# A change to a kernel

A Trainium2 kernel in raw Bass. Each change is traced through the code before it is run; then its result is given, and at the end why.

## The inputs

From the reference program:

~~~python
kernel_name = 'mk_cond_seq_d2_seqx_r2_d04e05'
~~~

The reference program's inputs, by name, type and shape:

~~~text
x: float32 [2, 2048, 512]
itok_B_34_63: int32 [2]
fside_Bx16xSxS_0: float32 [2, 16, 2048, 2048]
condB_theta: float32 [2]
condB_phi: float32 [2]
mask_Bx1xSxS_bk0: bool [2, 1, 2048, 2048]
L0_cond_W_ada: float32 [512, 1024]
L0_cond_b_ada: float32 [1024]
L0_cond_Wq: float32 [512, 512]
L0_cond_bq: float32 [512]
L0_cond_Wk: float32 [512, 512]
L0_cond_bk: float32 [512]
L0_cond_Wv: float32 [512, 512]
L0_cond_bv: float32 [512]
L0_cond_Wo: float32 [512, 512]
L0_cond_bo: float32 [512]
L0_cond_W1: float32 [512, 2048]
L0_cond_b1: float32 [2048]
L0_cond_W2: float32 [2048, 512]
L0_cond_b2: float32 [512]
L0_cond_g2: float32 [512]
L0_cond_beta2: float32 [512]
~~~

## The kernel

This version passes the check below. Parts that the changes do not touch are left out, as marked.

~~~python
import math
from contextlib import ExitStack
import numpy as np
import concourse.bass as bass
from concourse import mybir
F32 = mybir.dt.float32
F32R = mybir.dt.float32r
BF16 = mybir.dt.bfloat16
U8 = mybir.dt.uint8
I32 = mybir.dt.int32
ALU = mybir.AluOpType
ACT = mybir.ActivationFunctionType
AXIS_X = mybir.AxisListType.X
P = 128
B, S, D, F = 2, 2048, 512, 2048
H = 16
DH = D // H
DB = D // P
FB = F // P
TOK = 512
QT = TOK // P
# ... lines 22 to 26 left out
R = 2 * QT
TRIPS = B * S // (R * P) * H
# ... lines 29 to 35 left out
def chain(eng, sem, base):
    count = [0]
    def link(ins):
        count[0] += 1
        ins.then_inc(sem, 1)
        eng.wait_ge(sem, base + count[0])
    link.count = count
    return link
def phase_a(nc, sem, x, timestep, mask, theta, phi, W_ada, b_ada, Wq, bq, Wk, bk, Wv, bv, freqs,
            q_rows, k_rows, v_heads, xm_scratch, pen_scratch, ident, trig):
    with ExitStack() as ctx:
        def sb(name, shape, dt=F32):
            return ctx.enter_context(nc.sbuf_tensor(name, shape, dt))
# ... lines 49 to 71 left out
        std = sb("std", [P, QT])
        rstd = sb("rstd", [P, QT])
# ... lines 74 to 119 left out
        LN_LINKS, PART_LINKS = 4, 2 * DB
# ... lines 121 to 128 left out
        def _(pool):
            nc.gpsimd.memset(ident[:], 0.0).then_inc(const_ready, 1)
# ... lines 131 to 134 left out
        def _(sp):
            def row(v, n):
                return v.rearrange("(o n) -> o n", o=1).to_broadcast([P, n])
            sp.dma_start(freq[:], freqs.rearrange("(c p) -> p c", p=P), allow_slow_non_contiguous=True).then_inc(angles_in, 16)
            sp.dma_start(t_int[:], row(timestep, B)).then_inc(angles_in, 16)
            sp.dma_start(angle[:, 8:10], row(theta, B)).then_inc(angles_in, 16)
            sp.dma_start(angle[:, 10:12], row(phi, B)).then_inc(angles_in, 16)
            sp.dma_start(v_out[:], Wk.rearrange("(c p) n -> p c n", p=P)).then_inc(wk_in, 16)
            sp.dma_start(b_ada_all[:], row(b_ada, 2 * D)).then_inc(b_ada_in, 16)
# ... lines 144 to 147 left out
            sp.dma_start(bv_all[:], row(bv, D)).then_inc(bv_in, 16)
            sp.sem_inc(pen_stored, 16)
            for i in range(4):
                sp.sem_inc(stored[i], 16)
# ... lines 152 to 155 left out
            def tile(u):
                b, s = u // NS, u % NS
                for g in range(NG):
# ... lines 159 to 169 left out
                    if g < 2 * DB:
                        to = k_rows if g < DB else q_rows
                        parts = (part_hi, part_lo, part_lo, part_hi) if g < DB else (part_hi, part_lo, part_hi, part_lo)
# ... lines 173 to 175 left out
                    else:
                        sp.dma_start(v_heads[bass.ds(b * H, H), :, bass.ds((s * QT + i) * DH, DH)].rearrange("h p d -> p h d"),
                                     v_out[:, i, :].rearrange("p (h d) -> p h d", h=H)).then_inc(stored[i], 16)
# ... lines 179 to 187 left out
        def _(act):
            def load_x(u):
                act.dma_start(xin[:], x[bass.ds(u, 1)].rearrange("u (t p) n -> p (u t) n", p=P)).then_inc(x_in, 16)
            def load_mask(u):
                act.dma_start(mask_in[:], mask[bass.ds(u, 1)].rearrange("u (t p) n -> p (u t) n", p=P)).then_inc(mask_ld, 16)
            def permute(w, loaded):
                nc.scalar.copy(w[:].rearrange("p c (i d h) -> p (c i) d h", d=DH, h=4),
                               loaded.rearrange("p c (i h d) -> p (c i) d h", d=DH, h=4)).then_inc(by_dim_ready, 1)
            def spread(v):
                act.wait_ge(var_ready, v + 1)
                nc.scalar.activation(std[:], mean_var[:, :, 1], ACT.Sqrt, bias=eps_a[:]).then_inc(std_ready, 1)
            def copy_turned(v):
                for c in range(DB):
# ... lines 201 to 206 left out
                    nc.scalar.copy(xT[:, c, :], bankT[c][:]).then_inc(xt_ready, 1)
# ... lines 208 to 215 left out
            nc.scalar.copy(exact[:, 0, 0:P].rearrange("p (d h) -> p d h", h=4), by_dim(ident[:])).then_inc(by_dim_ready, 1)
            act.wait_ge(angles_ready, 1)
            nc.scalar.activation(trig[:], angle[:], ACT.Sin).then_inc(sines_ready, 1)
            act.wait_ge(sines_ready, 1)
            nc.scalar.activation(emb_sig[:], trig[:, 0:8], ACT.Sigmoid).then_inc(sines_ready, 1)
# ... lines 221 to 248 left out
        def _(dve):
            link = chain(dve, a_chain, 0)
# ... lines 251 to 274 left out
            nc.vector.tensor_copy(emb_wide[:], emb_act[:].rearrange("p (c o) -> p c o", o=1).to_broadcast([P, 8, P])).then_inc(emb_ready, 1)
# ... lines 276 to 278 left out
            def normalise(v, piece):
# ... lines 280 to 304 left out
                if piece == 5:
# ... lines 306 to 308 left out
                    dve.sem_inc(ln_chain, 1)
# ... lines 310 to 313 left out
            def modulation(b):
                dve.wait_ge(ada_ready, 2 * b + (1 if b == 0 else 2))
                nc.vector.scalar_tensor_tensor(out=scale1[:, b, :], in0=bankG[2 * b][:], scalar=1.0,
                                               in1=b_ada_all[:, 0:D], op0=ALU.add, op1=ALU.add).then_inc(ada_used, 1)
                dve.wait_ge(ada_ready, 2 * b + (2 if b == 0 else 3))
                nc.vector.tensor_tensor(shift[:, b, :], bankG[2 * b + 1][:], b_ada_all[:, D:2 * D], ALU.add).then_inc(ada_used, 1)
# ... lines 320 to 329 left out
            dve.sem_inc(proj_used, 4)
            dve.wait_ge(ada_used, 5)
            dve.wait_ge(bv_in, 16)
            def tile(u):
                link = chain(dve, part_chain, u * PART_LINKS)
                for g in range(NG):
# ... lines 336 to 338 left out
                    if g < 2 * DB:
                        bias, scale = (bias_col[:, 0], 1.0) if g < DB else (bias_col[:, 1], QSCALE)
                        nc.vector.tensor_scalar(exact[:, g % 2, :], bankG[i][:], bias[:, i:i + 1], scale, ALU.add, ALU.mult).then_inc(proj_used, 1)
# ... lines 342 to 344 left out
                    else:
                        nc.vector.tensor_tensor(v_out[:, i, :], bankG[i][:], bv_all[:], ALU.add).then_inc(proj_used, 1)
# ... lines 347 to 352 left out
        def _(pe):
# ... lines 354 to 391 left out
            pe.sem_inc(xt_psum, 4)
# ... lines 393 to 398 left out
                tile(u)
            tile(NU - 1)
class Programs:
    def __init__(self, sync, gpsimd, scalar, vector, tensor, left=None):
        self.sync, self.gpsimd, self.scalar, self.vector, self.tensor = sync, gpsimd, scalar, vector, tensor
# ... lines 404 to 414 stand in the diff
    CH = 2
    CW = S // CH
    N = 512
    QR = KB // 4
    PE_MASKED = 192
    POOL_MASKED = S - PE_MASKED
    GROUPS = B * S // (R * P)
    NT = TRIPS * R
    UNITS = TRIPS * 2
    assert QR * P == N
    def sb(name, shape, dt=F32):
        return ctx.enter_context(nc.sbuf_tensor(name, shape, dt))
    ring = sb("ring", [P, R, S])
    values = sb("values", [P, 2, KB, DH])
    penb = sb("penb", [P, R, S], BF16)
    probT = sb("probT", [P, 2, KB, TOK])
    low_part = sb("low_part", [P, R])
    low = sb("low", [P, R])
    ctxp = sb("ctxp", [P, TOK])
    identb = sb("identb", [P, P], BF16)
    with ExitStack() as rounded:
        keys = rounded.enter_context(nc.sbuf_tensor("keys", [P, 2, S], F32R))
        queries = rounded.enter_context(nc.sbuf_tensor("queries", [P, 2, TOK], F32R))
# ... lines 438 to 442 left out
    bias_in = [sem(f"bias_in{i}") for i in range(R)]
    pen_in = [sem(f"pen_in{i}") for i in range(R)]
# ... lines 445 to 448 left out
    masked = sem("masked")
    scored = sem("scored")
    added = sem("added")
    low_kept = sem("low_kept")
    exp_done = sem("exp_done")
    turned = sem("turned")
    out_act = sem("out_act")
    out_dve = sem("out_dve")
    pv_done = sem("pv_done")
    ctx_copied = sem("ctx_copied")
    ctx_stored = sem("ctx_stored")
    SCORED0, TURNED0, PV0 = 2 * R * CH, 4 * R, 2
    def turn_bank(t, n):
        return bankT[(0, 1, 2, 0)[n] if t % 2 == 0 else (2, 1, 0, 2)[n]]
    def sync(sp):
        def of_head(rows, b, h):
            group, member = b * DB + h // 4, h % 4
            return rows[bass.ds(group, 1)].rearrange("o (r m) n -> (o m) r n", m=4)[bass.ds(member, 1)].rearrange("o r n -> (o r) n")
        def load_head(b, pair, h, first):
            it = (b * (GROUPS // B) + pair) * H + h
            for j in range(R):
                i, hh, qt = it * R + j, j // QT, j % QT
                sp.wait_ge(turned, i * 4 + 4)
                sp.dma_start(ring[:, j, :], side[bass.ds(b * H + h, 1), bass.ds((pair * R + j) * P, P), :].rearrange("o q k -> (o q) k")).then_inc(bias_in[j], 16)
                if first:
                    sp.dma_start(penb[:, j, :], pen_scratch[bass.ds(b * NS + pair * 2 + hh, 1), :, qt * S:(qt + 1) * S].rearrange("o p n -> (o p) n")).then_inc(pen_in[j], 16)
                if j == 0:
                    sp.wait_ge(scored, it * R * CH + R * CH)
                    sp.dma_start(keys[:, bass.ds(it % 2, 1), :].rearrange("p o n -> p (o n)").bitcast(F32),
                                 of_head(k_rows, b, h)).then_inc(k_in, 16)
                if qt == 0:
                    sp.wait_ge(scored, it * R * CH + (R + QT * (1 + hh)) * CH)
                    sp.dma_start(queries[:, hh, :].bitcast(F32),
                                 of_head(q_rows, b, h)[:, bass.ds((pair * 2 + hh) * TOK, TOK)]).then_inc(q_in[hh], 16)
        with sp.Fori(0, B) as b:
            with sp.Fori(0, GROUPS // B) as pair:
                load_head(b, pair, 0, True)
                with sp.Fori(1, H) as h:
                    load_head(b, pair, h, False)
    def gpsimd(pool):
        with pool.Fori(0, GROUPS) as g:
            with pool.Fori(0, H) as h:
                for j in range(R):
                    pool.wait_ge(bias_in[j], (g * H + h) * 16 + 16)
                    pool.wait_ge(pen_in[j], g * 16 + 16)
                    nc.gpsimd.tensor_tensor(ring[:, j, 0:POOL_MASKED], ring[:, j, 0:POOL_MASKED], penb[:, j, 0:POOL_MASKED], ALU.add).then_inc(masked, 1)
    def known(v):
        return isinstance(v, int)
    def live(number, count):
        return not known(number) or 0 <= number < count
    def need(eng, s, v):
        if not known(v) or v > 0:
            eng.wait_ge(s, v)
    def trips(eng, step, after):
        for j in range(R):
            step(0, j)
# ... lines 505 to 510 stand in the diff
    def closing(it, j):
        return it * 2 - 2 if j < QT else it * 2 - 1
    def column(all_tiles, it, j):
        if known(it):
            return all_tiles[:, it, j:j + 1]
        return all_tiles[:, bass.ds(it, 1), j:j + 1].rearrange("p o n -> p (o n)")
    def vector(dve, after):
        nc.vector.tensor_copy(identb[:], ident[:]).then_inc(identb_ready, 1)
        def copy_quarter(it, j, n, lag):
            t, k = it * R + j - lag, (j - lag) % R
            hh, q = k // QT, k % QT
            if live(t, NT):
                dve.wait_ge(turned, TURNED0 + t * 4 + n + 1)
                if q == 0 and n == 2:
                    dve.wait_ge(pv_done, PV0 - 1 + (it * 2 if j == 2 else it * 2 + 1))
                nc.vector.tensor_copy(probT[:, hh, QR * n:QR * (n + 1), q * P:(q + 1) * P],
                                      turn_bank(k, n)[:].rearrange("p (c q) -> p c q", c=QR)).then_inc(out_dve, 1)
        def add(it, j, c):
            i = it * R + j
            if live(i, NT):
                dve.wait_ge(scored, SCORED0 + i * CH + c + 1)
                if c == 0:
                    dve.wait_ge(masked, i + 1)
                else:
                    dve.wait_ge(added, i * CH + c)
# ... lines 536 to 539 left out
                nc.vector.tensor_tensor_reduce(out=at, in0=scores[c][:], in1=at, scale=-1.0,
                                               scalar=low_part[:, j:j + 1] if c else -MASKED,
                                               op0=ALU.add, op1=ALU.min,
                                               accum_out=low[:, j:j + 1] if c else low_part[:, j:j + 1]).then_inc(added, 1)
# ... lines 544 to 549 left out
    def scalar(act, after):
        def load_values(it, hh):
            batch, h = it // (TRIPS // B), it % H
            act.dma_start(values[:, hh, :, :].rearrange("p k d -> p (k d)"),
                          v_heads[bass.ds(batch * H + h, 1)].rearrange("o p n -> (o p) n")).then_inc(v_in[hh], 16)
        act.sem_inc(ctx_stored, 16)
        load_values(0, 0)
        load_values(0, 1)
        def step(it, j):
            i = it * R + j
            if live(i - 1, NT):
                k, trip = (j - 1) % R, it if j else it - 1
                act.wait_ge(added, i * CH)
                if j == 0:
                    nc.scalar.copy(low_all[:, bass.ds(trip, 1), :].rearrange("p o n -> p (o n)"), low[:]).then_inc(low_kept, 1)
                nc.scalar.activation(ring[:, k, :], ring[:, k, :], ACT.Exp, bias=low[:, k:k + 1], scale=-1.0,
                                     accum_out=column(sums_all, trip, k)).then_inc(exp_done, 1)
            if live(i - 2, NT):
                k = (j - 2) % R
                hh, q = k // QT, k % QT
                for n in (0, 1):
                    act.wait_ge(turned, TURNED0 + (i - 2) * 4 + n + 1)
                    if q == 0 and n == 0:
                        act.wait_ge(pv_done, PV0 - 1 + (it * 2 if j == 2 else it * 2 + 1))
                    nc.scalar.copy(probT[:, hh, QR * n:QR * (n + 1), q * P:(q + 1) * P],
                                   turn_bank(k, n)[:].rearrange("p (c q) -> p c q", c=QR)).then_inc(out_act, 1)
            unit, hh = closing(it, j), 0 if j < QT else 1
            if j % QT == 1 and live(unit, UNITS):
                act.wait_ge(pv_done, PV0 + unit + 1)
                act.wait_ge(ctx_stored, unit * 16 + 16)
                nc.scalar.copy(ctxp[:], bank_ctx[:]).then_inc(ctx_copied, 1)
                if not known(it) or it < TRIPS:
                    load_values(it, hh)
# ... lines 583 to 589 stand in the diff
        pe.sem_inc(scored, SCORED0)
        pe.sem_inc(turned, TURNED0)
        pe.sem_inc(pv_done, PV0)
        pe.wait_ge(identb_ready, 1)
        def score(it, j, c):
            i, hh, q = it * R + j, j // QT, j % QT
            if live(i, NT):
                if j == 0 and c == 0:
                    pe.wait_ge(k_in, it * 16 + 16)
                if q == 0 and c == 0:
                    pe.wait_ge(q_in[hh], it * 16 + 16)
                need(pe, added, i * CH + c - 1)
            for n in range(CW // N):
                if n == CW // N - 1:
                    free_before_turn(it, j, c)
                if live(i, NT):
                    last = nc.tensor.matmul(scores[c][:, n * N:(n + 1) * N], queries[:, hh, q * P:(q + 1) * P],
                                            keys[:, bass.ds(it % 2, 1), c * CW + n * N:c * CW + (n + 1) * N].rearrange("p o n -> p (o n)"),
                                            start=True, stop=not (c == CH - 1 and n == CW // N - 1))
            if live(i, NT):
                if c == CH - 1:
                    pe.wait_ge(pen_in[j], (it // H) * 16 + 16)
                    last = nc.tensor.matmul(scores[c][:, CW - PE_MASKED:CW], identb[:], penb[:, j, POOL_MASKED:S],
                                            start=False, stop=True)
                last.then_inc(scored, 1)
        def free_before_turn(it, j, c):
            t = it * R + j - 2
            if live(t, NT):
                if c == 0:
                    pe.wait_ge(exp_done, t + 1)
                else:
                    need(pe, out_dve, t * 2 - 1)
        def turn(it, j, n):
# ... lines 623 to 636 left out
            if live(t, NT):
                last.then_inc(turned, 1)
# ... lines 639 to 641 left out
        def copied_before_weigh(it, j):
            n, unit, hh = weighed(it, j)
            if live(unit, UNITS):
                pe.wait_ge(out_act if n < 2 else out_dve, (unit * QT + QT - 1) * 2 + n % 2 + 1)
        def weigh(it, j):
            n, unit, hh = weighed(it, j)
            if live(unit, UNITS) and n == 0:
                pe.wait_ge(v_in[hh], it * 16 if j == 2 else it * 16 + 16)
                need(pe, ctx_copied, unit)
            for c in range(4):
                if live(unit, UNITS):
                    last = nc.tensor.matmul(bank_ctx[DH * c:DH * (c + 1), :], values[:, hh, QR * n + c, :],
                                            probT[:, hh, QR * n + c, :], start=(n == 0), stop=(n == 3))
            if live(unit, UNITS) and n == 3:
                last.then_inc(pv_done, 1)
# ... lines 657 to 659 left out
            turn(it, j, 0)
            turn(it, j, 1)
            weigh(it, j)
            turn(it, j, 2)
            turn(it, j, 3)
# ... lines 665 to 672 stand in the diff
        return ctx.enter_context(nc.sbuf_tensor(name, shape, dt))
    def f32(place):
        return place if place.dtype == F32 else place.bitcast(F32)
    def places(block, first, count):
        return f32(block[:, first:first + count, :]).rearrange("p r n -> p (r n)")
    ring, penb = left.ring, left.penb
    w1 = ring[:, 0:4, :]
    w2 = places(ring, 4, 4).rearrange("p (f n) -> p f n", n=D)
# ... lines 681 to 690 stand in the diff
    hn = early[:, 3 * DB * TOK:4 * DB * TOK].rearrange("p (t n) -> p t n", n=D)
    hT = late_half[:, 0:2 * DB * TOK].rearrange("p (a c n) -> p a c n", a=2, n=TOK)
    hidden = late_half[:, 2 * DB * TOK:3 * DB * TOK].rearrange("p (f n) -> p f n", n=TOK)
    y = late_half[:, 3 * DB * TOK:4 * DB * TOK].rearrange("p (t n) -> p t n", n=D)
    spare = f32(left.keys[:, 1, :])
    gate = spare[:, 0:2 * TOK].rearrange("p (a n) -> p a n", n=TOK)
    rot_a = spare[:, 2 * TOK:4 * TOK].rearrange("p (a n) -> p a n", n=D)
    rot_b = left.values[:].rearrange("p a k d -> p (a k d)").rearrange("p (a n) -> p a n", n=D)
    b1_col = sb("b1_col", [P, FB])
    b1_scaled = sb("b1_scaled", [P, FB])
# ... lines 701 to 708 stand in the diff
    rstd = sb("rstd_c", [P, QT])
    acc = [bank[:] for bank in left.bankT] + [left.bank_ctx[:]]
# ... lines 711 to 726 stand in the diff
    first_chain, first_var, first_std, first_hn = sem("first_chain"), sem("first_var"), sem("first_std"), sem("first_hn")
    c_chain = sem("c_chain")
    c_var, c_std = sem("c_var"), sem("c_std")
    hn_ready = sem("hn_ready")
    h_turned = sem("h_turned")
    hT_ready = sem("hT_ready")
# ... lines 733 to 737 left out
    rotated = sem("rotated")
    y_ready = sem("y_ready")
    y_stored = [sem(f"y_stored{i}") for i in range(2)]
    def need(eng, s, v):
        if not isinstance(v, int) or v > 0:
# ... lines 743 to 753 stand in the diff
            front(1, f)
        for f in range(FB + 2):
            ffn(1, f)
            front(2, f)
            late(0, f)
# ... lines 759 to 770 left out
    def sync(sp):
        def row(v):
            return v.rearrange("(o n) -> o n", o=1).to_broadcast([P, D])
        def after_scores(j):
            sp.wait_ge(left.scored, left.SCORED0 + (LAST + j + 1) * CH)
            sp.wait_ge(left.masked, LAST + j + 1)
# ... lines 777 to 785 stand in the diff
            sp.dma_start(w1[:, c, :], W1[c * P:(c + 1) * P, :]).then_inc(w1_in, 16)
        def load_w2(c):
            sp.dma_start(w2[:, 4 * c:4 * c + 4, :], W2.rearrange("(c p) n -> p c n", p=P)[:, 4 * c:4 * c + 4, :]).then_inc(w2_in, 16)
        sp.dma_start(b1_col[:], b1.rearrange("(c p) -> p c", p=P), allow_slow_non_contiguous=True).then_inc(vec_in, 16)
        sp.wait_ge(left.scored, left.SCORED0 + LAST * CH)
        sp.dma_start(wo, Wo.rearrange("(c p) n -> p c n", p=P)).then_inc(wo_in, 16)
        sp.wait_ge(left.ctx_stored, 16 + 2 * H * 16)
        after_scores(1)
        load_parts(first_parts[0], 0, 0, first_ld[0])
        after_turns(0)
# ... lines 796 to 802 stand in the diff
        load_xm(0)
        for c in (2, 3):
# ... lines 805 to 826 stand in the diff
        def add_parts(place, v, c):
# ... lines 828 to 836 stand in the diff
            pool.wait_ge(y_ready, u * QT + t + 1)
            pool.dma_start(out[bass.ds(u, 1), t * P:(t + 1) * P, :].rearrange("o p n -> (o p) n"),
                           rot_a[:, t % 2, :]).then_inc(y_stored[t % 2], 16)
# ... lines 840 to 855 stand in the diff
        for u in (NU - 2, NU - 1):
            for t in range(QT):
# ... lines 858 to 876 stand in the diff
        for c in range(DB):
# ... lines 878 to 885 stand in the diff
            if FB - DB <= f < FB:
                c = f - (FB - DB)
                act.wait_ge(h_turned, v * DB + c + 1)
                nc.scalar.copy(hT[:, bass.ds(v % 2, 1), c, :].rearrange("p o n -> p (o n)"), fore[c % 2]).then_inc(hT_ready, 1)
        def ffn(u, f):
            if isinstance(u, int) and u == 0 and f == 0:
                act.wait_ge(consts_ready, 1)
            if f < FB:
                act.wait_ge(up_done, u * FB + f + 1)
                act.wait_ge(hid_ready, u * FB + f + 3)
# ... lines 896 to 911 stand in the diff
                ins.then_inc(first_chain, 1)
                dve.wait_ge(first_chain, count[0])
# ... lines 914 to 939 stand in the diff
                dve.wait_ge(x2_ready, t + 1)
                dve.nop(nofuse=True)
                link(nc.vector.bn_stats(stats[:, t, :], x2[:, 0, t, :]))
                dve.nop(nofuse=True)
                nc.vector.bn_aggr(mean_var[:, t, :], stats[:, t, :]).then_inc(first_var, 1)
                dve.wait_ge(first_std, t + 1)
                link(nc.vector.reciprocal(rstd[:, t:t + 1], std[:, t:t + 1]))
                link(nc.vector.tensor_scalar(hn[:, t, :], x2[:, 0, t, :], mean_var[:, t, 0:1], rstd[:, t:t + 1], ALU.subtract, ALU.mult))
                link(nc.vector.tensor_tensor(hn[:, t, :], hn[:, t, :], g2_all, ALU.mult))
                nc.vector.tensor_tensor(hn[:, t, :], hn[:, t, :], beta2_all, ALU.add).then_inc(first_hn, 1)
            for t in range(QT):
                last = nc.vector.tensor_tensor(x2[:, 0, t, :], x2[:, 0, t, :], b2_all, ALU.add)
            link(last)
        def front(v, f):
            def link(ins, n):
# ... lines 955 to 974 stand in the diff
                nc.vector.tensor_tensor(x2_v[:, t, :], fore[t % 2], xm_in[:, t, :], ALU.add).then_inc(x2_ready, 1)
            if f == 9:
                dve.wait_ge(x2_ready, v * QT + QT)
# ... lines 978 to 999 stand in the diff
            if f == 12:
                for t in range(QT):
                    last = nc.vector.tensor_tensor(x2_v[:, t, :], x2_v[:, t, :], b2_all, ALU.add)
                link(last, LINKS)
        def ffn(u, f):
            if f < FB:
                dve.wait_ge(gate_ready, u * FB + f + 1)
                dve.wait_ge(down_done, u * FB + f + 1)
                nc.vector.scalar_tensor_tensor(out=hidden[:, f % 4, :], in0=up[f % 2], scalar=b1_col[:, f:f + 1],
                                               in1=gate[:, f % 2, :], op0=ALU.add, op1=ALU.mult).then_inc(hid_ready, 1)
            if f == FB + 1:
                dve.wait_ge(down_done, u * FB + FB + 4)
                for t in range(QT):
                    nc.vector.tensor_tensor(y[:, t, :], acc[t], of(x2, u)[:, t, :], ALU.add).then_inc(acc_read, 1)
        def late(u, t):
            if t < QT:
                dve.wait_ge(acc_read, u * QT + t + 5)
                need(dve, y_stored[t % 2], u * 32 + (t // 2) * 16)
                pairs = y[:, t, :].rearrange("p (n k e) -> p n k e", k=2, e=2)
                to_a = rot_a[:, t % 2, :].rearrange("p (n k e) -> p n k e", k=2, e=2)
                to_b = rot_b[:, t % 2, :].rearrange("p (n k e) -> p n k e", k=2, e=2)
                for k in range(2):
                    cos_k = cosines[:, bass.ds(u // NS, 1), k:k + 1].rearrange("p o n -> p (o n)")
                    sin_k = sines[:, bass.ds(u // NS, 1), k:k + 1].rearrange("p o n -> p (o n)")
                    nc.vector.tensor_scalar(to_a[:, :, k, :], pairs[:, :, k, :], cos_k, None, ALU.mult)
                    nc.vector.tensor_scalar(to_b[:, :, k, 0], pairs[:, :, k, 1], sin_k, None, ALU.mult)
# ... lines 1026 to 1045 stand in the diff
                last = nc.tensor.matmul(first_fore[t], ctxT[:, c, t * P:(t + 1) * P], wo[:, c, :], start=(c == 0), stop=(c == DB - 1))
            last.then_inc(wo_done, 1)
        def first_turn(t):
            pe.wait_ge(first_hn, t + 1)
            for c in range(DB):
                last = nc.tensor.transpose(acc[c][:, t * P:(t + 1) * P], hn[:, t, c * P:(c + 1) * P], ident[:])
# ... lines 1052 to 1069 stand in the diff
                    last = nc.tensor.matmul(fore[t % 2], ctxT[:, c, t * P:(t + 1) * P], wo[:, c, :], start=(c == 0), stop=(c == DB - 1))
                last.then_inc(wo_done, 1)
            elif FB - DB <= f < FB:
                c = f - (FB - DB)
                if c == 0:
                    pe.wait_ge(hn_ready, v)
                if c >= 2:
                    pe.wait_ge(hT_ready, v * DB + c - 1)
                for t in range(QT):
                    last = nc.tensor.transpose(fore[c % 2][:, t * P:(t + 1) * P], hn[:, t, c * P:(c + 1) * P], ident[:])
                last.then_inc(h_turned, 1)
        def ffn(u, f):
            if f == 0:
                pe.wait_ge(hT_ready, u * DB + DB)
                pe.wait_ge(w1_in, 64)
            if f < FB:
                pe.wait_ge(hid_ready, u * FB + f + 3)
                for c in range(DB):
                    last = nc.tensor.matmul(up[f % 2], w1[:, c, f * P:(f + 1) * P], hT[:, bass.ds(u % 2, 1), c, :].rearrange("p o n -> p (o n)"),
                                            start=(c == 0), stop=(c == DB - 1))
                last.then_inc(up_done, 1)
            if f >= 2:
                k = f - 2
                pe.wait_ge(hid_ready, u * FB + k + 5)
                if k == 0:
                    pe.wait_ge(w2_in, 64)
                    pe.wait_ge(acc_read, u * QT + 4)
                for t in range(QT):
# ... lines 1098 to 1107 stand in the diff
        first_wo(3)
        for t in range(1, QT):
            first_turn(t)
        supertiles(pe, ffn, front, nothing)
    return Programs(sync, gpsimd, scalar, vector, tensor, (scalar_between, vector_between, tensor_between))
def build(nc, a, out):
    q_rows = nc.dram_tensor("q_rows", (B * DB, 4 * P, S), F32, kind="Internal").ap()
    k_rows = nc.dram_tensor("k_rows", (B * DB, 4 * P, S), F32, kind="Internal").ap()
# ... lines 1116 to 1121 stand in the diff
            return ctx.enter_context(nc.semaphore(name))
        ident = ctx.enter_context(nc.sbuf_tensor("ident", [P, P], F32))
        sums_all = ctx.enter_context(nc.sbuf_tensor("sums_all", [P, TRIPS, R], F32))
        low_all = ctx.enter_context(nc.sbuf_tensor("low_all", [P, TRIPS, R], F32))
        trig = ctx.enter_context(nc.sbuf_tensor("trig", [P, 16], F32))
        phase_a(nc, sem, a["x"], a["itok_B_34_63"], a["mask_Bx1xSxS_bk0"], a["condB_theta"], a["condB_phi"],
                a["L0_cond_W_ada"], a["L0_cond_b_ada"], a["L0_cond_Wq"], a["L0_cond_bq"], a["L0_cond_Wk"], a["L0_cond_bk"],
                a["L0_cond_Wv"], a["L0_cond_bv"], a["freqs"], q_rows, k_rows, v_heads, xm_scratch, pen_scratch,
                ident, trig)
# ... lines 1131 to 1137 stand in the diff
        def _(sp):
            attention.sync(sp)
            final.sync(sp)
        @block.gpsimd
        def _(pool):
# ... lines 1143 to 1156 left out
_VECTORS = ["itok_B_34_63", "condB_theta", "condB_phi"] + ["L0_cond_" + n for n in
            ("W_ada", "b_ada", "Wq", "bq", "Wk", "bk", "Wv", "bv", "Wo", "bo", "W1", "b1", "W2", "b2", "g2", "beta2")]
def kernel(**inputs):
# ... lines 1160 to 1168 left out
    half = D // 2
# ... lines 1170 to 1175 left out
~~~

## The check

Each version is built for the chip and then run in the instruction-level simulator with its race detector on. The run must end, and the outputs must be finite and agree with the reference within bounds. A version can fail by a data race, a semaphore race, a deadlock, NaN or inf, wrong values, a read of memory that it has not written, or a refusal by the build. The simulator fills memory that was never written with NaN and refuses most reads of bytes that still belong to an earlier tile.

## Change 1, to the kernel above

~~~diff
--- before.py
+++ after.py
@@ -404,11 +404,11 @@
         self.left = left
 class Left:
     def __init__(self, ring, penb, probT, keys, queries, values, scores, bankT, bank_ctx,
-                 masked, scored, added, turned, pv_done, ctx_copied, ctx_stored, SCORED0, TURNED0, PV0):
+                 masked, scored, added, exp_done, turned, pv_done, ctx_copied, ctx_stored, SCORED0, TURNED0, PV0):
         self.ring, self.penb, self.probT = ring, penb, probT
         self.keys, self.queries, self.values = keys, queries, values
         self.scores, self.bankT, self.bank_ctx = scores, bankT, bank_ctx
-        self.masked, self.scored, self.added, self.turned = masked, scored, added, turned
+        self.masked, self.scored, self.added, self.exp_done, self.turned = masked, scored, added, exp_done, turned
         self.pv_done, self.ctx_copied, self.ctx_stored = pv_done, ctx_copied, ctx_stored
         self.SCORED0, self.TURNED0, self.PV0 = SCORED0, TURNED0, PV0
 def phase_b(nc, sem, ctx, side, q_rows, k_rows, v_heads, pen_scratch, ctx_scratch, ident, sums_all, low_all):
@@ -505,6 +505,7 @@
         with eng.Fori(1, TRIPS) as it:
             for j in range(R):
                 step(it, j)
+        after(-1)
         for j in range(R):
             step(TRIPS, j)
             after(j)
@@ -583,7 +584,7 @@
             if j % QT == 2 and live(unit, UNITS):
                 trip = it - 1
                 act.wait_ge(ctx_copied, unit + 1)
-                act.dma_start(ctx_scratch[bass.ds((trip // H) * 2 * H + hh * H + trip % H, 1)].rearrange("o p n -> (o p) n"),
+                act.dma_start(ctx_scratch[bass.ds((trip // H) * 2 * H + hh * H + trip % H, 1)].rearrange("o (d g) q -> (o g) d q", g=4),
                               ctxp[:]).then_inc(ctx_stored, 16)
         trips(act, step, after)
     def tensor(pe, after):
@@ -665,8 +666,9 @@
         trips(pe, step, after)
     return Programs(sync, gpsimd, scalar, vector, tensor,
                     Left(ring, penb, probT, keys_again, queries_again, values, scores, bankT, bank_ctx,
-                         masked, scored, added, turned, pv_done, ctx_copied, ctx_stored, SCORED0, TURNED0, PV0))
-def phase_c(nc, sem, ctx, left, ctx_scratch, xm_scratch, Wo, bo, W1, b1, W2, b2, g2, beta2, out, ident, trig, sums_all, low_all):
+                         masked, scored, added, exp_done, turned, pv_done, ctx_copied, ctx_stored, SCORED0, TURNED0, PV0))
+def phase_c(nc, sem, ctx, left, ctx_scratch, xm_scratch, Wo, bo, W1, b1, W2, b2, g2, beta2, out, ident, trig, sums_all, low_all,
+            recip_scratch):
     CH = 2
     LAST = (TRIPS - 1) * R
     def sb(name, shape, dt=F32):
@@ -681,10 +683,11 @@
     wo = f32(left.keys[:, 0, :]).rearrange("p (c n) -> p c n", n=D)
     parts = places(penb, 0, 4).rearrange("p (a k n) -> p a k n", a=2, n=TOK)
     xm_in = places(penb, 4, 2).rearrange("p (t n) -> p t n", n=D)
-    recip_wide = places(penb, 6, 1).rearrange("p (a t n) -> p a t n", a=2, n=P)
-    bo_all, b2_all = places(penb, 7, 1)[:, 0:D], places(penb, 7, 1)[:, D:2 * D]
-    g2_all, beta2_all = (f32(left.queries[:, i, :]) for i in range(2))
+    per_row = places(penb, 6, 1).rearrange("p (a n) -> p a n", n=TOK)
+    g2_all, beta2_all = places(penb, 7, 1)[:, 0:D], places(penb, 7, 1)[:, D:2 * D]
+    bo_all, b2_all = (left.queries[:, i, :] for i in range(2))
     first_parts = [parts[:, 0], parts[:, 1]] + [ring[:, i, :].rearrange("p (k n) -> p k n", n=TOK) for i in range(2)]
+    first_per_row = [per_row[:, 0], per_row[:, 1], ring[:, 4, 0:TOK], ring[:, 4, TOK:2 * TOK]]
     early, late_half = (left.probT[:, i].rearrange("p k n -> p (k n)") for i in range(2))
     ctxT = early[:, 0:DB * TOK].rearrange("p (c n) -> p c n", n=TOK)
     x2 = early[:, DB * TOK:3 * DB * TOK].rearrange("p (a t n) -> p a t n", a=2, n=D)
@@ -701,8 +704,6 @@
     eps_c = sb("eps_c", [P, 1])
     cosines = sb("cosines", [P, B, 2])
     sines = sb("sines", [P, B, 2])
-    undefined = sb("undefined", [P, H, QT])
-    recip = sb("recip", [P, H, QT])
     stats = sb("stats_c", [P, QT, 6])
     mean_var = sb("mean_var_c", [P, QT, 2])
     std = sb("std_c", [P, QT])
@@ -711,16 +712,21 @@
     fore = [left.scores[0][:, i * TOK:(i + 1) * TOK] for i in range(2)]
     up = [left.scores[1][:, i * TOK:(i + 1) * TOK] for i in range(2)]
     first_fore = fore + up
+    recip_rows, undefined = up
     vec_in = sem("vec_in")
     wo_in, w1_in, w2_in = sem("wo_in"), sem("w1_in"), sem("w2_in")
     consts_ready = sem("consts_ready")
+    bo_in = sem("bo_in")
     first_ld = [sem(f"first_ld{i}") for i in range(DB)]
+    per_row_ld = sem("per_row_ld")
     part_ld, xm_ld = [sem(f"part_ld{i}") for i in range(2)], sem("xm_ld")
     halved = sem("halved")
     summed = sem("summed")
+    recip_chain = sem("recip_chain")
     recip_ready = sem("recip_ready")
-    wide_ready = sem("wide_ready")
     recip_turned = sem("recip_turned")
+    recip_copied = sem("recip_copied")
+    recip_stored = [sem(f"recip_stored{i}") for i in range(2)]
     ctxT_ready = sem("ctxT_ready")
     wo_done = sem("wo_done")
     x2_ready = sem("x2_ready")
@@ -743,11 +749,10 @@
             eng.wait_ge(s, v)
     def of(buffer, u):
         return buffer[:, bass.ds(u % 2, 1)].rearrange("p o t n -> p (o t) n")
-    def in_unit(all_tiles, v):
-        by_group = all_tiles[:].rearrange("p (g h) (k t) -> p g k h t", h=H, t=QT)
-        if isinstance(v, int):
-            return by_group[:, v // 2, v % 2]
-        return by_group[:, bass.ds(v // 2, 1), bass.ds(v % 2, 1)].rearrange("p g k h t -> p (g k) h t")
+    GROUPS = TRIPS // H
+    GC = H * R
+    def of_groups(all_tiles, first, count):
+        return all_tiles[:, first * H:(first + count) * H, :].rearrange("p t r -> p (t r)")
     def supertiles(eng, ffn, front, late):
         for f in range(FB + 2):
             ffn(0, f)
@@ -777,9 +782,11 @@
         def after_turns(j):
             sp.wait_ge(left.turned, left.TURNED0 + (LAST + j + 1) * 4)
         def load_parts(to, v, c, signal):
-            for k in range(4):
-                sp.dma_start(to[DH * k:DH * (k + 1)],
-                             ctx_scratch[bass.ds(v * H + 4 * c + k, 1)].rearrange("o (g d) q -> d (o g) q", d=DH)).then_inc(signal, 16)
+            sp.dma_start(to.rearrange("p k n -> p (k n)"),
+                         ctx_scratch[bass.ds(v * H + 4 * c, 4)].rearrange("h (d g) q -> (h d) (g q)", g=4)).then_inc(signal, 16)
+        def load_per_row(to, group, half, c, signal):
+            sp.dma_start(to, recip_scratch[bass.ds(group * H + 4 * c, 4), bass.ds(half * TOK, TOK)]
+                         .rearrange("h (o n) -> h o n", o=1).to_broadcast([4, DH, TOK])).then_inc(signal, 16)
         def load_xm(v):
             sp.dma_start(xm_in, xm_scratch[bass.ds(v, 1)].rearrange("o p (t n) -> p (o t) n", n=D)).then_inc(xm_ld, 16)
         def load_w1(c):
@@ -796,7 +803,7 @@
         load_parts(first_parts[2], 0, 2, first_ld[2])
         after_scores(3)
         load_parts(first_parts[1], 0, 1, first_ld[1])
-        sp.dma_start(g2_all, row(g2)).then_inc(vec_in, 16)
+        sp.dma_start(bo_all, row(bo)).then_inc(bo_in, 16)
         after_turns(1)
         load_parts(first_parts[3], 0, 3, first_ld[3])
         after_scores(5)
@@ -805,22 +812,29 @@
             after_turns(c)
             load_w1(c)
         after_scores(7)
+        sp.dma_start(b2_all, row(b2)).then_inc(vec_in, 16)
+        sp.dma_start(g2_all, row(g2)).then_inc(vec_in, 16)
         sp.dma_start(beta2_all, row(beta2)).then_inc(vec_in, 16)
-        sp.dma_start(bo_all, row(bo)).then_inc(vec_in, 16)
-        sp.dma_start(b2_all, row(b2)).then_inc(vec_in, 16)
-        for c in range(4):
+        after_turns(4)
+        sp.wait_ge(recip_stored[0], 16)
+        for c in range(DB):
+            load_per_row(first_per_row[c], 0, 0, c, per_row_ld)
+        for c in range(1, 4):
             after_turns(4 + c)
             load_w2(c)
         for c in range(2):
             sp.wait_ge(ctxT_ready, 3 + c)
             load_w1(c)
+        load_w2(0)
         def load(v):
             sp.wait_ge(left.ctx_stored, 16 + (v // 2 + 1) * (2 * H * 16))
             for c in range(DB):
                 sp.wait_ge(ctxT_ready, v * DB + c - 1)
                 load_parts(parts[:, c % 2], v, c, part_ld[c % 2])
+                load_per_row(per_row[:, c % 2], v // 2, v % 2, c, part_ld[c % 2])
             sp.wait_ge(x2_ready, v * QT)
             load_xm(v)
+        sp.wait_ge(recip_stored[1], 16)
         with sp.Fori(1, NU) as v:
             load(v)
     def gpsimd(pool):
@@ -828,9 +842,13 @@
             nc.gpsimd.tensor_tensor(place[:, 0:2, :], place[:, 0:2, :], place[:, 2:4, :], ALU.add).then_inc(halved, 1)
             pool.wait_ge(halved, v * DB + c + 1)
             nc.gpsimd.tensor_tensor(place[:, 0, :], place[:, 0, :], place[:, 1, :], ALU.add).then_inc(summed, 1)
-        def parts_of(v, c):
-            pool.wait_ge(part_ld[c % 2], (v - 1) * 128 + (c // 2) * 64 + 64)
+        def context(v, c):
+            pool.wait_ge(part_ld[c % 2], (v - 1) * 64 + (c // 2) * 32 + 32)
             add_parts(parts[:, c % 2], v, c)
+            pool.wait_ge(summed, v * DB + c + 1)
+            if c == 0:
+                pool.wait_ge(wo_done, v * QT)
+            nc.gpsimd.tensor_tensor(ctxT[:, c, :], parts[:, c % 2, 0, :], per_row[:, c % 2], ALU.mult).then_inc(ctxT_ready, 1)
         def finish(u, t):
             pool.wait_ge(rotated, u * QT + t + 1)
             nc.gpsimd.tensor_tensor(rot_a[:, t % 2, :], rot_a[:, t % 2, :], rot_b[:, t % 2, :], ALU.add).then_inc(y_ready, 1)
@@ -840,16 +858,17 @@
         for c in range(DB):
             pool.wait_ge(first_ld[c], 64)
             add_parts(first_parts[c], 0, c)
+        pool.wait_ge(first_hn, QT)
         for c in range(DB):
-            parts_of(1, c)
+            context(1, c)
         def between(v):
-            parts_of(v, 0)
-            parts_of(v, 1)
+            context(v, 0)
+            context(v, 1)
             finish(v - 2, 0)
             finish(v - 2, 1)
-            parts_of(v, 2)
+            context(v, 2)
             finish(v - 2, 2)
-            parts_of(v, 3)
+            context(v, 3)
             finish(v - 2, 3)
         with pool.Fori(2, NU) as v:
             between(v)
@@ -858,19 +877,17 @@
                 finish(u, t)
         for i in range(2):
             pool.wait_ge(y_stored[i], NU * QT // 2 * 16)
-    def widen(act, v, c):
-        act.wait_ge(recip_ready, v + 1)
-        need(act, recip_turned, v * DB + c - 1)
-        nc.scalar.copy(recip_wide[:, c % 2].rearrange("p t (h d) -> p t h d", d=DH),
-                       recip[:, 4 * c:4 * c + 4, :].rearrange("p h (t o) -> p t h o", o=1).to_broadcast([P, QT, 4, DH])).then_inc(wide_ready, 1)
+    def keep_rows(act, first, count, n):
+        act.wait_ge(recip_turned, n)
+        nc.scalar.copy(of_groups(low_all, first, count), recip_rows[:, first * GC:(first + count) * GC]).then_inc(recip_copied, 1)
+        act.wait_ge(recip_copied, n)
+        act.dma_start(recip_scratch[first * H:(first + count) * H, :].rearrange("(g h) (j q) -> (h j) g q", h=H, q=P),
+                      of_groups(low_all, first, count).rearrange("p (g q) -> p g q", q=P)).then_inc(recip_stored[n - 1], 16)
     def scalar_between(act, j):
         if j == 0:
-            widen(act, 0, 0)
-            widen(act, 0, 1)
-        if j == 3:
-            widen(act, 0, 2)
-            widen(act, 0, 3)
+            keep_rows(act, 0, 1, 1)
     def scalar(act):
+        keep_rows(act, 1, GROUPS - 1, 2)
         for t in range(QT):
             act.wait_ge(first_var, t + 1)
             nc.scalar.activation(std[:, t:t + 1], mean_var[:, t, 1:2], ACT.Sqrt, bias=eps_c[:]).then_inc(first_std, 1)
@@ -878,8 +895,6 @@
             act.wait_ge(h_turned, c + 1)
             nc.scalar.copy(hT[:, 0, c, :], acc[c]).then_inc(hT_ready, 1)
         def front(v, f):
-            if 1 <= f <= DB:
-                widen(act, v, f - 1)
             if f == 10:
                 act.wait_ge(c_var, v)
                 nc.scalar.activation(std[:], mean_var[:, :, 1], ACT.Sqrt, bias=eps_c[:]).then_inc(c_std, 1)
@@ -896,16 +911,19 @@
                 nc.scalar.activation(gate[:, f % 2, :], up[f % 2], ACT.Sigmoid, scale=1.702,
                                      bias=b1_scaled[:, f:f + 1]).then_inc(gate_ready, 1)
         supertiles(act, ffn, front, nothing)
-    def divisors(dve, v):
-        nc.vector.tensor_scalar(undefined[:], in_unit(low_all, v), 2.0, 0.0, ALU.mult, ALU.mult)
-        nc.vector.reciprocal(recip[:], in_unit(sums_all, v)).then_inc(c_chain, 1)
-        dve.wait_ge(c_chain, v * 7 + 1)
-        nc.vector.tensor_tensor(recip[:], recip[:], undefined[:], ALU.add).then_inc(recip_ready, 1)
+    def divisors(dve, first, count, n):
+        cols = slice(first * GC, (first + count) * GC)
+        sums = of_groups(sums_all, first, count)
+        nc.vector.tensor_scalar(undefined[:, cols], of_groups(low_all, first, count), 2.0, 0.0, ALU.mult, ALU.mult)
+        nc.vector.reciprocal(sums, sums).then_inc(recip_chain, 1)
+        dve.wait_ge(recip_chain, n)
+        nc.vector.tensor_tensor(sums, sums, undefined[:, cols], ALU.add).then_inc(recip_ready, 1)
     def vector_between(dve, j):
-        if j == 0:
-            divisors(dve, 0)
+        if j == -1:
+            dve.wait_ge(left.added, TRIPS * R * CH)
+            divisors(dve, 0, 1, 1)
     def vector(dve):
-        LINKS = 7
+        LINKS = 6
         def first_front():
             def link(ins):
                 count[0] += 1
@@ -914,26 +932,25 @@
             count = [0]
             def context(c):
                 dve.wait_ge(summed, c + 1)
-                dve.wait_ge(recip_turned, c + 1)
-                nc.vector.tensor_tensor(ctxT[:, c, :], first_fore[c], first_parts[c][:, 0, :], ALU.mult).then_inc(ctxT_ready, 1)
+                nc.vector.tensor_tensor(ctxT[:, c, :], first_parts[c][:, 0, :], first_per_row[c], ALU.mult).then_inc(ctxT_ready, 1)
             nc.vector.memset(eps_c[:], EPS)
             for b in range(B):
                 for k in range(2):
                     nc.vector.tensor_copy(sines[:, b, k:k + 1], trig[:, 8 + 2 * k + b:9 + 2 * k + b])
                     nc.vector.tensor_copy(cosines[:, b, k:k + 1], trig[:, 12 + 2 * k + b:13 + 2 * k + b])
-            dve.wait_ge(left.pv_done, left.PV0 + 2 * TRIPS - 1)
-            context(0)
-            context(1)
-            dve.wait_ge(vec_in, 80)
-            nc.vector.tensor_scalar(b1_scaled[:], b1_col[:], 1.702, None, ALU.mult).then_inc(consts_ready, 1)
+            dve.wait_ge(left.exp_done, TRIPS * R)
+            divisors(dve, 1, GROUPS - 1, 2)
+            dve.wait_ge(bo_in, 16)
             dve.wait_ge(xm_ld, 16)
-            for t in range(2):
-                nc.vector.tensor_tensor(xm_in[:, t, :], xm_in[:, t, :], bo_all, ALU.add)
-            context(2)
-            context(3)
-            for t in range(2, QT):
+            for t in range(QT):
                 last = nc.vector.tensor_tensor(xm_in[:, t, :], xm_in[:, t, :], bo_all, ALU.add)
             link(last)
+            dve.wait_ge(left.pv_done, left.PV0 + 2 * TRIPS - 1)
+            dve.wait_ge(per_row_ld, DB * 16)
+            for c in range(DB):
+                context(c)
+            dve.wait_ge(vec_in, 64)
+            nc.vector.tensor_scalar(b1_scaled[:], b1_col[:], 1.702, None, ALU.mult).then_inc(consts_ready, 1)
             for t in range(QT):
                 dve.wait_ge(wo_done, t + 1)
                 nc.vector.tensor_tensor(x2[:, 0, t, :], first_fore[t], xm_in[:, t, :], ALU.add).then_inc(x2_ready, 1)
@@ -955,20 +972,11 @@
                 ins.then_inc(c_chain, 1)
                 dve.wait_ge(c_chain, v * LINKS + n)
             x2_v = of(x2, v)
-            if f == 0:
-                need(dve, wide_ready, v * DB)
-                divisors(dve, v)
-                need(dve, wo_done, v * QT)
-            if 1 <= f <= DB:
-                c = f - 1
-                dve.wait_ge(summed, v * DB + c + 1)
-                dve.wait_ge(recip_turned, v * DB + c + 1)
-                nc.vector.tensor_tensor(ctxT[:, c, :], fore[c % 2], parts[:, c % 2, 0, :], ALU.mult).then_inc(ctxT_ready, 1)
             if f == 4:
                 dve.wait_ge(xm_ld, v * 16 + 16)
                 for t in range(QT):
                     last = nc.vector.tensor_tensor(xm_in[:, t, :], xm_in[:, t, :], bo_all, ALU.add)
-                link(last, 2)
+                link(last, 1)
             if 5 <= f < 9:
                 t = f - 5
                 dve.wait_ge(wo_done, v * QT + t + 1)
@@ -978,22 +986,22 @@
                 dve.nop(nofuse=True)
                 for t in range(QT):
                     last = nc.vector.bn_stats(stats[:, t, :], x2_v[:, t, :])
-                link(last, 3)
+                link(last, 2)
                 dve.nop(nofuse=True)
                 for t in range(QT):
                     last = nc.vector.bn_aggr(mean_var[:, t, :], stats[:, t, :])
                 last.then_inc(c_var, 1)
             if f == 10:
                 dve.wait_ge(c_std, v)
-                link(nc.vector.reciprocal(rstd[:], std[:]), 4)
+                link(nc.vector.reciprocal(rstd[:], std[:]), 3)
                 need(dve, h_turned, v * DB)
                 for t in range(QT):
                     last = nc.vector.tensor_scalar(hn[:, t, :], x2_v[:, t, :], mean_var[:, t, 0:1], rstd[:, t:t + 1], ALU.subtract, ALU.mult)
-                link(last, 5)
+                link(last, 4)
             if f == 11:
                 for t in range(QT):
                     last = nc.vector.tensor_tensor(hn[:, t, :], hn[:, t, :], g2_all, ALU.mult)
-                link(last, 6)
+                link(last, 5)
                 for t in range(QT):
                     last = nc.vector.tensor_tensor(hn[:, t, :], hn[:, t, :], beta2_all, ALU.add)
                 last.then_inc(hn_ready, 1)
@@ -1026,20 +1034,18 @@
                     last = nc.vector.tensor_scalar(to_b[:, :, k, 1], pairs[:, :, k, 0], sin_k, -1.0, ALU.mult, ALU.mult)
                 last.then_inc(rotated, 1)
         first_front()
-        dve.sem_inc(c_chain, LINKS - 1)
+        dve.sem_inc(c_chain, LINKS)
         dve.sem_inc(hid_ready, 4)
         dve.sem_inc(acc_read, 4)
         supertiles(dve, ffn, front, late)
-    def turn_recip(pe, v, c, bank):
-        for t in range(QT):
-            last = nc.tensor.transpose(bank[:, t * P:(t + 1) * P], recip_wide[:, c % 2, t, :], ident[:])
+    def turn_recip(pe, first, count, n):
+        pe.wait_ge(recip_ready, n)
+        for g in range(first, first + count):
+            last = nc.tensor.transpose(recip_rows[:, g * GC:(g + 1) * GC], of_groups(sums_all, g, 1), ident[:])
         last.then_inc(recip_turned, 1)
     def tensor_between(pe, j):
-        if j in (2, 4):
-            pe.wait_ge(left.added, TRIPS * R * CH)
-            for c in (j - 2, j - 1):
-                pe.wait_ge(wide_ready, c + 1)
-                turn_recip(pe, 0, c, first_fore[c])
+        if j == 0:
+            turn_recip(pe, 0, 1, 1)
     def tensor(pe):
         def first_wo(t):
             for c in range(DB):
@@ -1052,18 +1058,11 @@
                 if t == QT - 1:
                     last.then_inc(h_turned, 1)
         def front(v, f):
-            if 1 <= f <= DB:
-                c = f - 1
-                pe.wait_ge(wide_ready, v * DB + c + 1)
-                if c < 2:
-                    need(pe, hT_ready, v * DB - 1 + c)
-                else:
-                    pe.wait_ge(ctxT_ready, v * DB + c - 1)
-                turn_recip(pe, v, c, fore[c % 2])
-            elif 5 <= f < 9:
+            if 5 <= f < 9:
                 t = f - 5
                 if t < 2:
                     pe.wait_ge(ctxT_ready, v * DB + DB)
+                    pe.wait_ge(hT_ready, v * DB - 1 + t)
                 else:
                     pe.wait_ge(x2_ready, v * QT + t - 1)
                 for c in range(DB):
@@ -1098,10 +1097,12 @@
                     last = nc.tensor.matmul(acc[t], hidden[:, k % 4, t * P:(t + 1) * P], w2[:, k, :], start=(k == 0), stop=(k == FB - 1))
                 last.then_inc(down_done, 1)
         pe.sem_inc(down_done, 4)
+        turn_recip(pe, 1, GROUPS - 1, 2)
         pe.wait_ge(wo_in, 16)
         pe.wait_ge(ctxT_ready, DB)
         first_wo(0)
         first_wo(1)
+        pe.wait_ge(recip_copied, 2)
         first_wo(2)
         pe.wait_ge(left.ctx_copied, 2 * TRIPS)
         first_turn(0)
@@ -1116,6 +1117,7 @@
     v_heads = nc.dram_tensor("v_heads", (B * H, P, KB * DH), F32, kind="Internal").ap()
     xm_scratch = nc.dram_tensor("xm_scratch", (NU, P, QT * D), F32, kind="Internal").ap()
     pen_scratch = nc.dram_tensor("pen_scratch", (NU, P, QT * S), BF16, kind="Internal").ap()
+    recip_scratch = nc.dram_tensor("recip_scratch", (TRIPS, R * P), F32, kind="Internal").ap()
     ctx_scratch = nc.dram_tensor("ctx_scratch", (NU * H, P, TOK), F32, kind="Internal").ap()
     with ExitStack() as ctx:
         def sem(name):
@@ -1131,7 +1133,7 @@
         attention = phase_b(nc, sem, ctx, a["fside_Bx16xSxS_0"], q_rows, k_rows, v_heads, pen_scratch, ctx_scratch, ident, sums_all, low_all)
         final = phase_c(nc, sem, ctx, attention.left, ctx_scratch, xm_scratch, a["L0_cond_Wo"], a["L0_cond_bo"], a["L0_cond_W1"],
                         a["L0_cond_b1"], a["L0_cond_W2"], a["L0_cond_b2"], a["L0_cond_g2"], a["L0_cond_beta2"], out, ident, trig,
-                        sums_all, low_all)
+                        sums_all, low_all, recip_scratch)
         scalar_between, vector_between, tensor_between = final.left
         block = ctx.enter_context(nc.Block())
         @block.sync
~~~

### Trace

1. The diff, in order:
   - `Left` now also carries `exp_done`.
   - `trips` gains `after(-1)` before the closing steps.
   - The context store in phase b is reordered to `o (d g) q -> (o g) d q`.
   - `phase_c` takes `recip_scratch`. `per_row` takes penb row 6. g2/beta2 move to penb row 7, and bo/b2 move to `left.queries`. `first_per_row` uses `per_row` and ring row 4.
   - `undefined` and `recip` leave SBUF. `recip_rows, undefined = up` puts them in `scores[1]`.
   - New semaphores: `bo_in`, `per_row_ld`, `recip_chain`, `recip_copied`, `recip_stored`. `wide_ready` goes.
   - `in_unit` is replaced by `of_groups`, with GROUPS = 64/16 = 4 and GC = 128.
   - `load_parts` becomes one DMA, and `load_per_row` is added. The sync order of the vectors and of w2 changes.
   - The Pool engine gets `context`, which also writes ctxT.
   - ACT gets `keep_rows`. DVE's `divisors` works per group range, and LINKS drops from 7 to 6.
   - PE's `turn_recip` works per group. PE's `front` loses its turning branch.
   - `build` adds the DRAM tensor `recip_scratch`.

2. Layout of the stored contexts. bank_ctx partition is g*32+d. The store sends it to scratch row d*4+g: the destination pattern is [g, d, q] and walks partitions in order. The load reads `h (d g) q -> (h d) (g q)`: d steps 2048 elements and h steps 65536 = 32*2048, so the group merges. Partition h*32+d gets four partials of 512 each, which `add_parts` sums. The values agree. The two sides have shapes [4,32,512] and [128,512] with equal counts and order; the Trainium skill does not say whether the builder objects.

3. Layout of the reciprocals. The transpose of group g gives partition h*8+j, column g*128+q. The store pattern `(g h) (j q) -> (h j) g q` has h step 1024 and j step 128, so h and j merge (8*128 = 1024). Row = trip, column = j*128+q. The load picks rows group*16+4c to +3 and columns half*512 to +511, each repeated over 32 partitions. This matches head h, half hh = j//4.

4. PSUM use of `scores[1]`. It has 1024 fp32, two 2 KiB banks: `recip_rows` is one, `undefined` the other. Can the closing trip still write them? `dve.wait_ge(left.added, TRIPS * R * CH)` = 1024 means every score was read, and `score` is not live at it=64. The sum `tensor_tensor(sums, sums, undefined...)` has one PSUM input, which is legal.

5. Do the hooks at the end of phase b lock up? DVE signals `recip_ready` 1 before its step(64,0), needing only its own adds of tile 511. PE after step(64,0) waits for that 1, transposes, and increments `recip_turned`. ACT after its step(64,0) waits for 1. ACT has by then copied tile 510's quarters, which PE's tile-510 turns need. No cycle appears here.

6. ACT's copy of `recip_rows[:, 0:128]` against PE's second `turn_recip` in that same bank. ACT waits `recip_copied` 1 before its step(64,1), where it copies quarter 0 of tile 511 out of bankT[2]. PE's quarter 3 of tile 511 reuses bankT[2], and PE's second turning follows it. The wait inside `turn` is left out; the reuse itself requires it. Nothing against the change is printed.

7. `divisors(dve, 1, 3, 2)` follows `dve.wait_ge(left.exp_done, TRIPS * R)` = 512. That covers every accumulated sum and also the last `low_all` copy, which ACT issued ahead of the last exp on its FIFO. `first_wo(2)`, which writes up[0], waits `recip_copied` 2. Order holds.

8. New places. bo in queries[:,0] is loaded after scores of j=3, the last user of half 0. b2, g2 and beta2 load after j=7. ring row 4 is loaded after `after_turns(4)`, and `load_w2(0)` comes after ctxT_ready 4. Whether `left.queries` is F32 rests on lines left out (`queries_again`). If it were F32R, a DMA from sync would be a cast, which the Trainium skill's DMA page (Bandwidth & Descriptors) gives to GpSimd only. The name suggests a fresh F32 allocation, but this stays open.

9. Semaphore counts for the loaded parts, steady trips. For v≥1, each c adds 16 (`load_parts`) + 16 (`load_per_row`) to `part_ld[c%2]`, two values of c per semaphore, 64 per v. `context` waits (v-1)*64 + (c//2)*32 + 32: v=1 gives 32 and 64; v=3 gives 160 and 192. These are full counts.

10. The same for the first unit. `load_parts(first_parts[0], 0, 0, first_ld[0])` now ends in a single `.then_inc(signal, 16)`; before, `for k in range(4)` gave 4*16 = 64. The Pool engine still runs
    `pool.wait_ge(first_ld[c], 64)`
    as a context line of the diff. Does anything else raise `first_ld[c]`? The four sync calls each name one `first_ld` once. The first per-row loads signal `per_row_ld` instead. The later loads signal `part_ld`. Each `first_ld[c]` therefore stops at 16.

11. Following it: Pool waits at c=0 for 64 with the value 16. `add_parts(first_parts[0], 0, 0)` is never issued, so `summed` stays 0. DVE reaches `context(0)` and waits `summed` ≥ 1. `ctxT_ready` stays 0, so PE stops at `pe.wait_ge(ctxT_ready, DB)`, sync stops at `ctxT_ready` 3, and ACT stops at `first_var` 1. Every engine is stuck, on every schedule.

12. Remaining counts. `vec_in` gets b1, b2, g2 and beta2 = 64, as waited. `bo_in` gets 16. `per_row_ld` gets 4*16 = 64 = `DB * 16`. c_chain: links 1 to 6 with LINKS=6, base raised by `sem_inc(c_chain, LINKS)`. w1 and w2 each still get four loads. Pool's `wo_done` ≥ v*QT before rewriting ctxT replaces DVE's wait.

13. Weighing: the wait of 64 on a semaphore that ends at 16 is certain and comes at the start of the final phase. The unseen dtype of `queries_again` and the unequal DMA shapes are only possible build refusals. No unordered access was found ahead of the stall. The forecast is that the run hangs, with Pool on `first_ld[0]`.

Verdict before the run: it deadlocks (chance of passing: 3 in 100).

### Result

The version deadlocked.

~~~text
DeadlockException: Deadlock detected!
simulate(): machine quiescent with 62 timeline(s) still parked — deadlock:
  core 0 I-1514: parked on SemWait { wait: SyncWait { sync_type: semaphore, id: 192, ant_name: Some("ctxT_ready"), wait_mode: sem_ge_imm, wait_value: Some(3), wait_reg: None }, receive_overhead_ns: 0 }
  core 0 I-1672: parked on SemWait { wait: SyncWait { sync_type: semaphore, id: 176, ant_name: Some("first_ld0"), wait_mode: sem_ge_imm, wait_value: Some(64), wait_reg: None }, receive_overhead_ns: 35 }
  core 0 I-2152: parked on SemWait { wait: SyncWait { sync_type: semaphore, id: 196, ant_name: Some("first_var"), wait_mode: sem_ge_imm, wait_value: Some(1), wait_reg: None }, receive_overhead_ns: 8 }
[cut]
~~~

## Trying a fix

Steps 10 and 11 found this fault: `first_ld0` is parked at wait value 64, while the single DMA of the new `load_parts` raises it only to 16. The `ctxT_ready` 3 and `first_var` 1 waits follow from it. The cut list shows no more. Pool's wait must ask for 16.

~~~diff
--- before.py
+++ after.py
@@ -857,5 +857,5 @@
                            rot_a[:, t % 2, :]).then_inc(y_stored[t % 2], 16)
         for c in range(DB):
-            pool.wait_ge(first_ld[c], 64)
+            pool.wait_ge(first_ld[c], 16)
             add_parts(first_parts[c], 0, c)
         pool.wait_ge(first_hn, QT)
~~~

One DMA raises each `first_ld[c]` by 16, so 16 is its full count and all four Pool waits share the mended line. The `part_ld`, `per_row_ld`, `vec_in` and `c_chain` counts already match. The stall hid the whole final phase: an ordering fault in the new `context` or `recip_rows` paths, or wrong reciprocals, could still show. The waits on `ctxT_ready`, `wo_done` and `recip_copied` appear to cover the reused places, so a pass is expected. Chance of passing: 88 in 100.

The patched version passed the check.

The run confirms that the wait of 16 lets the kernel end with agreeing outputs; it was not run on a chip. The patch cures the fault, adds no order and gives up nothing of the change. "The stall hid the whole final phase" is false: in the failing run sync had passed `sp.wait_ge(recip_stored[0], 16)`, and ACT `keep_rows(act, 1, GROUPS - 1, 2)`. No other printed wait needs mending.

## Why change 1 failed

A wait for at least a count passes only if the increments on its semaphore add up to at least that count. The rule comes from the code. Before the change, the `for k in range(4)` loop in `load_parts` gave 4*16 = 64, which the unchanged Pool line asked for. The Trainium skill's DMA page (Bandwidth & Descriptors) adds that the full 16 means all of one DMA's data has landed, so the lower wait still guards the load. A chip would hang on the same arithmetic (not run).

The trace in hindsight. The forecast was right, by the real cause: steps 10 and 11 decided it, and they hold. Recounted: 64 trips, 1024 adds, 512 exps, `part_ld` at 32 and 64 for v=1 and at 160 and 192 for v=3, `vec_in` at 64. The patched version keeps the two doubts of steps 2 and 8, the unequal DMA shapes and the unseen dtype behind `left.queries`, so neither is a build refusal. Step 6 leaned on the left-out wait inside `turn`; the pass shows no conflict there in the simulator. Step 1 is wrong that `recip` moves to `scores[1]`: `divisors` now forms the reciprocals in place in `sums_all`, and `recip_rows` holds only their transposes.

To carry over. When a helper's several DMAs are merged into one, recount every semaphore that is passed to it as an argument, and check each wait on it, including a first-unit wait that stands in another engine's program and that the diff shows only as context.
